# Filler matmuls on the tensor engine during the prologue and first tile

A Trainium2 kernel in raw Bass, reviewed for correctness before it was run.

## The reference

~~~python
import numpy as np
import jax
import jax.numpy as jnp
def _softmax(x, axis=-1):
    return jax.nn.softmax(x, axis=axis)
def _gelu(x):
    return jax.nn.gelu(x, approximate=True)
def _silu(x):
    return jax.nn.silu(x)
def _sigmoid(x):
    return jax.nn.sigmoid(x)
def _layernorm(x, axis=-1, eps=1e-05):
    m = jnp.mean(x, axis=axis, keepdims=True)
    v = jnp.var(x, axis=axis, keepdims=True)
    return (x - m) / jnp.sqrt(v + eps)
def _scatter_add(tgt, idx, src, axis=0):
    return tgt.at[idx].add(src)
def _segment_sum(src, seg, n):
    return jax.ops.segment_sum(src, seg, n)
kernel_name = 'mk_vit_tower_d1_tok_img4096_r4_1325e6'
def setup_inputs(seed: int=0):
    np.random.seed(seed)
    _w = jnp.asarray
    def _rec_inputs():
        import jax
        import jax.numpy as jnp
        _rk = jax.random.key(seed)
        x = -0.0064186 + 0.999588 * jax.random.normal(jax.random.fold_in(_rk, 1), (16, 128, 64, 2), jnp.float32)
        return x
    x = _rec_inputs()
    def _L0_tok_setup():
        import jax, jax.numpy as jnp
        import numpy as np
        import math
        H, N, C, L_VAL = (128, 64, 1, 1024)
        EPS = 1e-07
        def _reciprocal(x, epsilon):
            xc = jnp.conj(x)
            return xc / (x * xc + epsilon)
        key = jax.random.key(seed)
        k1, k2, k3 = jax.random.split(key, 3)
        log_dt = math.log(0.001) + jax.random.uniform(k1, (H,), dtype=jnp.float32) * (math.log(0.1) - math.log(0.001))
        log_dt = jnp.tile(log_dt[:, None], (1, 2))
        lam_im = jax.random.normal(k2, (N,), dtype=jnp.float32)
        Lambda = jnp.stack([-0.5 * jnp.ones((N,), jnp.float32), lam_im], axis=-1)
        W = jax.random.normal(k3, (C, H, N, 2), dtype=jnp.float32)
        return {'log_dt': log_dt, 'Lambda': Lambda, 'W': W, 'L': L_VAL}
    _L0_tok_all = _L0_tok_setup()
    _L0_tok_in = {k: v for k, v in _L0_tok_all.items() if k in ('log_dt', 'Lambda')}
    del _L0_tok_all
    def _L0_attn_setup():
        import jax, jax.numpy as jnp
        import numpy as np
        BLOCK_H = 32
        BLOCK_W = 32
        N_FEAT = 1024
        K_FEAT = 1024
        key = jax.random.key(seed)
        k1, k2, k3 = jax.random.split(key, 3)
        data = jax.random.normal(k1, (4, 256, K_FEAT), dtype=jnp.float32)
        weight = jax.random.normal(k2, (N_FEAT, K_FEAT), dtype=jnp.float32) * 0.02
        nb, kb = (N_FEAT // BLOCK_H, K_FEAT // BLOCK_W)
        block_pattern = jax.random.randint(k3, (nb, kb), 0, 2, dtype=jnp.int32)
        mask = jnp.repeat(jnp.repeat(block_pattern, BLOCK_H, axis=0), BLOCK_W, axis=1)
        return {'data': data, 'weight': weight, 'mask': mask}
    _L0_attn_all = _L0_attn_setup()
    _L0_attn_in = {k: v for k, v in _L0_attn_all.items() if k in ('weight', 'mask')}
    del _L0_attn_all
    def _L0_ffn_setup():
        import jax, jax.numpy as jnp
        import numpy as np
        def sparsemax(z):
            E = z.shape[-1]
            z_sorted = -jnp.sort(-z, axis=-1)
            z_cum = jnp.cumsum(z_sorted, axis=-1)
            k = jnp.arange(1, E + 1, dtype=z.dtype)
            support = 1.0 + k * z_sorted > z_cum
            k_z = jnp.sum(support, axis=-1, keepdims=True)
            tau_sum = jnp.take_along_axis(z_cum, k_z.astype(jnp.int32) - 1, axis=-1)
            tau = (tau_sum - 1.0) / k_z.astype(z.dtype)
            return jnp.maximum(z - tau, 0.0)
        key = jax.random.key(seed)
        ks = jax.random.split(key, 6)
        B, S, D_IN, D_OUT, E, R = (8, 512, 1024, 1024, 8, 16)
        x = jax.random.normal(ks[0], (B, S, D_IN), dtype=jnp.float32)
        W_base = jax.random.normal(ks[1], (D_OUT, D_IN), dtype=jnp.float32) * D_IN ** (-0.5)
        b_base = jax.random.normal(ks[2], (D_OUT,), dtype=jnp.float32) * 0.01
        W_router = jax.random.normal(ks[3], (E, D_IN), dtype=jnp.float32) * D_IN ** (-0.5)
        b_router = jnp.zeros((E,), dtype=jnp.float32)
        lora_A = jax.random.normal(ks[4], (E, D_IN, R), dtype=jnp.float32) * D_IN ** (-0.5)
        lora_B = jnp.zeros((E, R, D_OUT), dtype=jnp.float32)
        return {'x': x, 'W_base': W_base, 'b_base': b_base, 'W_router': W_router, 'b_router': b_router, 'lora_A': lora_A, 'lora_B': lora_B}
    _L0_ffn_all = _L0_ffn_setup()
    _L0_ffn_in = {k: v for k, v in _L0_ffn_all.items() if k in ('W_base', 'b_base', 'W_router', 'b_router', 'lora_A', 'lora_B')}
    del _L0_ffn_all
    return {'x': x, 'L0_tok_log_dt': _L0_tok_in['log_dt'], 'L0_tok_Lambda': _L0_tok_in['Lambda'], 'L0_attn_weight': _L0_attn_in['weight'], 'L0_attn_mask': _L0_attn_in['mask'], 'L0_ffn_W_base': _L0_ffn_in['W_base'], 'L0_ffn_b_base': _L0_ffn_in['b_base'], 'L0_ffn_W_router': _L0_ffn_in['W_router'], 'L0_ffn_b_router': _L0_ffn_in['b_router'], 'L0_ffn_lora_A': _L0_ffn_in['lora_A'], 'L0_ffn_lora_B': _L0_ffn_in['lora_B']}
def reference(x, L0_tok_log_dt, L0_tok_Lambda, L0_attn_weight, L0_attn_mask, L0_ffn_W_base, L0_ffn_b_base, L0_ffn_W_router, L0_ffn_b_router, L0_ffn_lora_A, L0_ffn_lora_B):
    import jax
    import jax.numpy as jnp
    def _L0_tok_ref(log_dt, Lambda, W, L):
        import jax, jax.numpy as jnp
        import numpy as np
        import math
        H, N, C, L_VAL = (128, 64, 1, 1024)
        EPS = 1e-07
        def _reciprocal(x, epsilon):
            xc = jnp.conj(x)
            return xc / (x * xc + epsilon)
        Lam = Lambda[:, 0] + 1j * Lambda[:, 1]
        Wc = W[..., 0] + 1j * W[..., 1]
        dt = jnp.exp(log_dt)
        dt_Lambda = dt[:, None, 0] * Lambda[None, :, 0] + 1j * (dt[:, None, 1] * Lambda[None, :, 1])
        pos = jnp.arange(L, dtype=jnp.float32)
        gt0 = (Lam.real > 0).astype(dt_Lambda.real.dtype)
        P_max = jax.lax.stop_gradient(dt_Lambda * (gt0 * (L - 1)))
        dt_Lambda_neg = dt_Lambda * (1 - 2 * gt0)
        num = jnp.exp(dt_Lambda_neg) - 1
        den = jnp.exp(dt_Lambda_neg * L) - 1
        Wc = Wc * num * _reciprocal(den * Lam, EPS)
        P = dt_Lambda[..., None] * pos - P_max[..., None]
        K = jnp.einsum('chn,hnl->chl', Wc, jnp.exp(P))
        return K.real.astype(jnp.float32)
    def _L0_attn_ref(data, weight, mask):
        import jax, jax.numpy as jnp
        import numpy as np
        BLOCK_H = 32
        BLOCK_W = 32
        N_FEAT = 1024
        K_FEAT = 1024
        N, K = weight.shape
        nb, kb = (N // BLOCK_H, K // BLOCK_W)
        block_mask = mask.reshape(nb, BLOCK_H, kb, BLOCK_W).astype(jnp.float32).sum(axis=(1, 3)) > 0
        elem_mask = jnp.repeat(jnp.repeat(block_mask, BLOCK_H, axis=0), BLOCK_W, axis=1)
        w_masked = weight * elem_mask.astype(weight.dtype)
        out = jnp.einsum('bsk,nk->bsn', data, w_masked)
        return out
    def _L0_ffn_ref(x, W_base, b_base, W_router, b_router, lora_A, lora_B):
        import jax, jax.numpy as jnp
        import numpy as np
        def sparsemax(z):
            E = z.shape[-1]
            z_sorted = -jnp.sort(-z, axis=-1)
            z_cum = jnp.cumsum(z_sorted, axis=-1)
            k = jnp.arange(1, E + 1, dtype=z.dtype)
            support = 1.0 + k * z_sorted > z_cum
            k_z = jnp.sum(support, axis=-1, keepdims=True)
            tau_sum = jnp.take_along_axis(z_cum, k_z.astype(jnp.int32) - 1, axis=-1)
            tau = (tau_sum - 1.0) / k_z.astype(z.dtype)
            return jnp.maximum(z - tau, 0.0)
        base_out = jnp.einsum('bsd,od->bso', x, W_base) + b_base
        logits = jnp.einsum('bsd,ed->bse', x, W_router) + b_router
        weights = sparsemax(logits)
        h = jnp.einsum('bsd,edr->bser', x, lora_A)
        expert_out = jnp.einsum('bser,bse,ero->bso', h, weights, lora_B)
        return base_out + expert_out
    h = _L0_tok_ref(L0_tok_log_dt, L0_tok_Lambda, x, 1024)
    h = h + _L0_attn_ref(_layernorm(h, axis=-1), L0_attn_weight, L0_attn_mask)
    h = h + _L0_ffn_ref(_layernorm(h, axis=-1), L0_ffn_W_base, L0_ffn_b_base, L0_ffn_W_router, L0_ffn_b_router, L0_ffn_lora_A, L0_ffn_lora_B)
    return h
_drawn_inputs = setup_inputs
def setup_inputs(seed=0):
    import zlib
    import numpy as np
    out = dict(_drawn_inputs(seed))
    spreads = {'L0_ffn_b_router': (0.0, 0.344), 'L0_ffn_lora_B': (0.0, 0.1)}
    factors = {'L0_ffn_b_base': 6.447}
    for name, (base, spread) in spreads.items():
        noise = np.random.default_rng([zlib.crc32(name.encode()), seed]).standard_normal(out[name].shape)
        drawn = base * np.exp(spread * noise) if base else spread * noise
        out[name] = jnp.asarray(drawn.astype(out[name].dtype))
    for name, factor in factors.items():
        out[name] = (out[name] * factor).astype(out[name].dtype)
    return out
~~~

## The kernel before

This version passed the check below.

Parts that the change does not touch are left out, as marked.

~~~python
import concourse.bass as bass
from concourse import mybir
from contextlib import ExitStack
C, H, N, L = 16, 128, 64, 1024
E, R = 8, 16
P = 128
HT = P // C
TILES = H // HT
KC = L // P
HALF = 512
NA, NB1, NB0 = 8, 8, 16
NM = NA + NB0 + NB1
SA, SB0, SB1 = slice(0, NA), slice(NA, NA + NB0), slice(NA + NB0, NM)
CAT = E * R + E
NWT = L // P
LN_EPS, REC_EPS = 1e-5, 1e-7
K_ID, K_BLK, K_MUL, K_OFF, K_COL = 0, P, 2 * P, 2 * P + NM, 2 * P + 2 * NM
COL_G, COL_H, COL_S, COL_NS, COL_BX, COL_BY, COL_HALF, COL_BQ, COL_EPS = range(9)
K_ALL = K_COL + 9
ROUND = 12582912.0
TWO_PI = 6.28318500518798828125
INV_TWO_PI = 0.15915494309189535
LOG2E, LN2_HI, LN2_LO = 1.4426950408889634, 0.693359375, -2.12194440054690583e-4
DT_STEPS = 14
ROUNDS = (slice(0, 2 * HT), slice(2 * HT, H))
ARG_STEPS, Q_NORM, Q_STEPS = 2, 10, 12
# ... lines 27 to 43 left out
def build_vit_tower(nc, x, log_dt, lam, w_attn, mask, w_base, b_base, w_router, b_router, lora_a, lora_b,
                    consts, out):
    F, FR, I32, BF = mybir.dt.float32, mybir.dt.float32r, mybir.dt.int32, mybir.dt.bfloat16
    ALU, ACT, AX = mybir.AluOpType, mybir.ActivationFunctionType, mybir.AxisListType
    with ExitStack() as ctx:
        def sb(name, shape, dt=F):
            return ctx.enter_context(nc.sbuf_tensor(name, shape, dt))
        def sb_twice(raw_name, raw_shape, raw_dt, name, shape):
            with nc.sbuf_tensor(raw_name, raw_shape, raw_dt) as raw:
                pass
            return raw, sb(name, shape, FR)
        def ps(name, shape):
            return ctx.enter_context(nc.psum_tensor(name, shape, F))
        def sem(name):
            return ctx.enter_context(nc.semaphore(name))
# ... lines 59 to 68 left out
        dt_k, dt_r, dt_p, dt_w = (sb(n, [P, 2]) for n in ("dt_k", "dt_r", "dt_p", "dt_w"))
        kst = sb("kst", [P, K_ALL])
        lam_sb = sb("lam_sb", [P, 2])
        dec, turn = sb("dec", [P, H]), sb("turn", [P, H])
# ... lines 73 to 98 left out
        gs, tau = sb("gs", [P, 6, E]), sb("tau", [P, 1])
        cat = sb("cat", [P, CAT])
        wa_sum, wa_neg = sb("wa_sum", [P, NWT]), sb("wa_neg", [P, NWT])
        mask_sum = sb("mask_sum", [P, NWT, L // 32])
        acc_a = ps("acc_a", [P, L])
        acc_b = ps("acc_b", [P, L])
        turnp = ps("turnp", [P, L])
        small = ps("small", [P, HALF])
        xps = ps("xps", [P, HALF])
        consts_in, ldt_in, lam_in, bias_in, biasr_in, lora_in, lorb_in, rt_in, x_in = (sem(n) for n in (
            "consts_in", "ldt_in", "lam_in", "bias_in", "biasr_in", "lora_in", "lorb_in", "rt_in", "x_in"))
        wa_in = [sem(f"wa_in{j}") for j in range(NWT)]
        wb_in = [sem(f"wb_in{j}") for j in range(NWT)]
        mask_in = [sem(f"mask_in{j}") for j in range(NWT)]
        out_stored = [sem("out_stored0"), sem("out_stored1")]
        dt_step, dt_t, turn_step, arg_step, arg_a, arg_f = (sem(n) for n in (
            "dt_step", "dt_t", "turn_step", "arg_step", "arg_a", "arg_f"))
        tanh_done, half_sines, tanh_step, tanh_reciprocal, qstep, norm_reciprocal, q_ready = (sem(n) for n in (
            "tanh_done", "half_sines", "tanh_step", "tanh_reciprocal", "qstep", "norm_reciprocal", "q_ready"))
        mask_summed, blk_ready = sem("mask_summed"), sem("blk_ready")
        wa_masked, wa_mean, wa_centred, wa_t, wa_high, wa_copied, wa_low = (sem(n) for n in (
            "wa_masked", "wa_mean", "wa_centred", "wa_t", "wa_high", "wa_copied", "wa_low"))
        wa_low_direct, wa_mean_last, wa_centred_last = (sem(n) for n in (
            "wa_low_direct", "wa_mean_last", "wa_centred_last"))
        wb_t, wb_high, wb_low = (sem(n) for n in ("wb_t", "wb_high", "wb_low"))
        rt_t, rt_copied, cat_hi, cat_lo = (sem(n) for n in ("rt_t", "rt_copied", "cat_hi", "cat_lo"))
        lorb_hi, lorb_lo = sem("lorb_hi"), sem("lorb_lo")
        x_twice, w_ready, tab_chain, tab_exponent, tab_phase, tab_exp, tab_sin = (sem(n) for n in (
            "x_twice", "w_ready", "tab_chain", "tab_exponent", "tab_phase", "tab_exp", "tab_sin"))
        v_chain, b_chain, v_ready, b_ready = sem("v_chain"), sem("b_chain"), sem("v_ready"), sem("b_ready")
        k_out = sem("k_out")
        rows_out = nc.dram_tensor("rows_out", (4, 32, L), F, kind="Internal").ap()
        kt_ready, kt_hi, kt_lo, kt_turned, h1_in, h1_summed, h1_stat, h1_dev = (sem(n) for n in (
            "kt_ready", "kt_hi", "kt_lo", "kt_turned", "h1_in", "h1_summed", "h1_stat", "h1_dev"))
        attn_ready, rs1_chain, h2_ready, h2_mean, h2_centred, h2_square, h2_dev, rs2_chain = (sem(n) for n in (
            "attn_ready", "rs1_chain", "h2_ready", "h2_mean", "h2_centred", "h2_square", "h2_dev", "rs2_chain"))
        h2t_ready, h2t_hi, h2t_lo, cat_ready, gate_chain, hw_ready = (sem(n) for n in (
            "h2t_ready", "h2t_hi", "h2t_lo", "cat_ready", "gate_chain", "hw_ready"))
        hwt_ready, hwt_hi, hwt_lo, ffn_ready, bias_added, out_ready = (sem(n) for n in (
            "hwt_ready", "hwt_hi", "hwt_lo", "ffn_ready", "bias_added", "out_ready"))
        mean_added = sem("mean_added")
        ident = kst[:, K_ID:K_ID + P]
        def col(i):
            return kst[:, K_COL + i:K_COL + i + 1]
        flat = lambda b: b[:, :, :, :].rearrange("p x y z -> p (x y z)")
        wa_rows = [wa_raw[:, j, :] for j in range(NWT)]
        wb_rows = [wb_raw[:, j, :] for j in range(NWT)]
        mask_rows = [mask_raw[:, j, :] for j in range(NWT)]
        rt_rows = E * KC
        rt_stage = hw_sb[0:rt_rows, :, :].rearrange("p e r -> p (e r)")
        cat_raw = wr_raw[:, :, 1, :]
        slot = [b[:, 2 * H * i:2 * H * (i + 1)].rearrange("p (s h) -> p s h", s=2)
                for b in (lb_raw, bias) for i in range(4)]
        def block_bank(j):
            bank = acc_a[:, HALF:L] if j % 2 else acc_a[:, 0:HALF] if j < NWT // 2 else small
            return bank[:, 0:L // 32]
        BY_POOL = (1, 3, 5)
        CENTRE_LAST = 4
        HK = KC // 2
        def raw_half(i):
            return wa_raw[:, i // 2, (i % 2) * HALF:(i % 2 + 1) * HALF]
        def half_bank(i):
            return acc_b[:, (i % 2) * HALF:(i % 2 + 1) * HALF]
        def raws(n):
            return sum(2 for j in BY_POOL if j < n // 2) + (n % 2 if n // 2 in BY_POOL else 0)
        def half_of(w, i):
            return w[:, i // 2, (i % 2) * HK:(i % 2 + 1) * HK, :].rearrange("p k n -> p (k n)")
        G, Q, HG = 4, 4, HT // 4
        kt_pairs = turnp[:, :].rearrange("p (g a x) -> p g a x", g=G, a=NA)
        v_second = turnp[:, :].rearrange("p (h a c) -> p h a c", h=HT, a=NA)
        def by_pair(v):
            return v[:, :, :].rearrange("p a (g x) -> p g a x", g=G)
        def turned_of(t):
            return tmp[:, :] if not later(t, 2) else flat(b_sb)
        h_n = lambda v, n: v.rearrange("p (h n) -> p h n", n=n)
        two_h_n = lambda v, n: v.rearrange("p (i h n) -> p i h n", i=2, n=n)
        spare, spare_lo = h2[0], x1_raw
        u_1, er_1 = h_n(spare[:, 0:HT * NM], NM), h_n(spare[:, HT * NM:2 * HT * NM], NM)
        xy_1, pp_1, qq_1 = (two_h_n(spare[:, a:b], n) for a, b, n in (
            (HALF, HALF + 2 * HT * NA, NA), (HALF + 2 * HT * NA, HALF + 4 * HT * NA, NB1),
            (HALF + 4 * HT * NA, HALF + 4 * HT * NA + 2 * HT * NB0, NB0)))
        g_1, h_1 = (h_n(spare_lo[:, i * HT * (NA + NB0):(i + 1) * HT * (NA + NB0)], NA + NB0) for i in range(2))
        k_1 = h_n(spare_lo[:, 0:HT * NM], NM)
        a_1 = h_n(spare_lo[:, HALF:HALF + HT * NB1], NB1)
        x_v = x.rearrange("c (t h) n r -> t h c (n r)", h=HT)
        out_v = out.rearrange("c (t h) l -> t h c l", h=HT)
        lora_v = lora_a.rearrange("e (k p) r -> k p e r", p=P)
        LOOP = range(2, TILES - 4)
        def steps(eng, step):
            with eng.Fori(0, len(LOOP) // 2) as i:
                for u in range(2):
                    step(i * 2 + (LOOP.start + u), (LOOP.start + u) % 2)
            for t in range(LOOP.stop, TILES):
                step(t, t % 2)
        def whole(b):
            return b[:, :, :, :]
        def phases_of(t):
            return (u_1, k_1, g_1, h_1, a_1) if at(t, 1) else (u_t[:, :, :], k_t, g_t, h_t, a_t[:, :, :])
        def er_of(t):
            return er_1 if at(t, 1) else er_t[:, :, :]
        def sines_of(t):
            return (xy_1, pp_1, qq_1) if at(t, 1) else (whole(xy), whole(pp), whole(qq))
        def b_factors(t, i):
            _, p_, q_ = sines_of(t)
            return (p_[:, i].unsqueeze(3).to_broadcast([P, HT, NB1, NB0]),
                    q_[:, i].unsqueeze(2).to_broadcast([P, HT, NB1, NB0]))
        def b_terms(b):
            return b[:, :].rearrange("p (h x y) -> p h x y", h=HT, x=NB1)
        def real(t):
            return not isinstance(t, int) or 0 <= t < TILES
        def later(t, first):
            return not isinstance(t, int) or t >= first
        def at(t, n):
            return isinstance(t, int) and t == n
        def x2_of(t):
            return (x1_hi, x1_lo) if at(t, TILES - 1) else (x2_hi, x2_lo)
        def x1_of(t):
            return (x2_hi, x2_lo) if at(t, 0) else (x1_hi, x1_lo)
        block = ctx.enter_context(nc.Block())
        @block.sync
        def _(sp):
            def load_x(t):
                if later(t, 1):
                    sp.wait_ge(x_twice, t)
                sp.dma_start(xn[:, :, :].rearrange("p n r -> p (n r)"), x_v[t]).then_inc(x_in, 16)
            def k_rows(t):
                sp.wait_ge(kt_turned, t + 1)
                if at(t, 1):
                    sp.wait_ge(h2_ready, t)
                for q in range(Q):
                    sp.dma_start(rows_out[:, :, q * 256:(q + 1) * 256].rearrange("g r x -> r g x"),
                                 turned_of(t)[q * 32:(q + 1) * 32, :].rearrange("r (g x) -> r g x", g=G)).then_inc(k_out, 16)
                sp.wait_ge(k_out, (t + 1) * 16 * Q)
                sp.dma_start(h1[:, :], rows_out.rearrange("g r l -> (g r) l")).then_inc(h1_in, 16)
            sp.dma_start(ldt[:, :], log_dt).then_inc(ldt_in, 16)
            sp.dma_start(kst[:, :], consts).then_inc(consts_in, 16)
            for j in range(NWT):
                sp.dma_start(mask_rows[j], mask[j * P:(j + 1) * P, :]).then_inc(mask_in[j], 16)
                sp.dma_start(wa_rows[j], w_attn[j * P:(j + 1) * P, :]).then_inc(wa_in[j], 16)
            load_x(1)
            for j in range(NWT):
                sp.dma_start(wb_rows[j], w_base[j * P:(j + 1) * P, :]).then_inc(wb_in[j], 16)
            for k in range(KC):
                sp.dma_start(cat_raw[:, k, 0:E * R].rearrange("p (e r) -> p e r", e=E), lora_v[k]).then_inc(lora_in, 16)
            load_x(2)
            sp.dma_start(bias_r[:, :], b_router.partition_broadcast(P)).then_inc(biasr_in, 16)
            k_rows(0)
            k_rows(1)
            sp.wait_ge(q_ready, len(ROUNDS))
            sp.dma_start(lb_raw[:, :], lora_b.rearrange("e r l -> (e r) l")).then_inc(lorb_in, 16)
            sp.dma_start(bias[:, :], b_base.partition_broadcast(P)).then_inc(bias_in, 16)
            load_x(3)
            k_rows(2)
            load_x(4)
            def store(t, par, cols=slice(0, L)):
                sp.dma_start(out_v[t][:, :, cols], h2[par][:, cols]).then_inc(out_stored[par], 16)
            sp.wait_ge(out_ready, 1)
            store(0, 0)
            def step(t, par):
                if real(t + 3):
                    load_x(t + 3)
                if real(t + 1):
                    k_rows(t + 1)
                sp.wait_ge(out_ready, t)
                store(t - 1, 1 - par)
            steps(sp, step)
            for n in range(2):
                sp.wait_ge(out_ready, TILES + n)
                store(TILES - 1, 1, slice(n * HALF, (n + 1) * HALF))
            sp.wait_ge(out_stored[0], 8 * TILES)
            sp.wait_ge(out_stored[1], 8 * TILES + 16)
        @block.tensor
        def _(pe):
            def block_sums(j):
                pe.wait_ge(mask_summed, j + 1)
                if j >= 2:
                    pe.wait_ge(wa_masked, j - 1)
                pe.matmul(block_bank(j), kst[:, K_BLK:K_BLK + P], mask_sum[:, j, :],
                          start=True, stop=True).then_inc(blk_ready, 1)
            def dt_transposes():
                pe.wait_ge(consts_in, 16)
                pe.wait_ge(dt_step, DT_STEPS)
                for r in range(2):
                    mm = pe.transpose(small[:, r * P:(r + 1) * P], dt_p[:, r:r + 1].to_broadcast([P, P]), ident)
                mm.then_inc(dt_t, 1)
            def wa_transposes(j):
                if j < CENTRE_LAST:
                    pe.wait_ge(wa_centred, j + 1)
                else:
                    pe.wait_ge(wa_centred_last, j + 1 - CENTRE_LAST)
                for i in (2 * j, 2 * j + 1):
                    if i >= 2:
                        pe.wait_ge(wa_high, i - 1)
                        if (i - 2) // 2 in BY_POOL:
                            pe.wait_ge(wa_copied, raws(i - 1))
                        else:
                            pe.wait_ge(wa_low_direct, i - 1 - raws(i - 1))
                    for k in range(HK):
                        every_eighth = wa_rows[j].rearrange("p (n k) -> p k n", k=KC)[:, i % 2 * HK + k, :]
                        mm = pe.transpose(half_bank(i)[:, k * P:(k + 1) * P], every_eighth, ident)
                    mm.then_inc(wa_t, 1)
            def wa_rows_ready(n):
                pe.wait_ge(wa_high, 2 * n)
                pe.wait_ge(wa_low, raws(2 * n) // 2)
                pe.wait_ge(wa_low_direct, 2 * n - raws(2 * n))
            def wb_half(i):
                j = i // 2
                if i >= 2:
                    pe.wait_ge(wb_high, i - 1)
                    pe.wait_ge(wb_low, i - 1)
                else:
                    pe.wait_ge(wa_high, 2 * NWT)
                    pe.wait_ge(wa_copied, raws(2 * NWT))
                    pe.wait_ge(wa_low_direct, 2 * NWT - raws(2 * NWT))
                pe.wait_ge(wb_in[j], 16)
                for k in range(HK):
                    c = (i % 2 * HK + k) * P
                    mm = pe.transpose(half_bank(i)[:, k * P:(k + 1) * P], wb_rows[j][:, c:c + P], ident)
                mm.then_inc(wb_t, 1)
            def x_transposes(t):
                pe.wait_ge(x_twice, t + 1)
                if later(t, 1):
                    pe.wait_ge(v_ready, t)
                for r in range(2):
                    mm = pe.transpose(xps[:, r * P:(r + 1) * P], xd[:, r, :, :].rearrange("p d n -> p (d n)"), ident)
                mm.then_inc(w_ready, 1)
            def k_transposed(t):
                pe.wait_ge(v_ready, t + 1)
                pe.wait_ge(b_ready, t + 1)
                if later(t, 1):
                    pe.wait_ge(kt_turned, t)
                for h in range(HT):
                    mm = pe.matmul(kt_pairs[:, h // HG, :, h % HG * C:(h % HG + 1) * C],
                                   b_sb[:, h, :, :].rearrange("p x y -> p (x y)"),
                                   v_sb[:, h, :, :], start=True, stop=True)
                mm.then_inc(kt_ready, 1)
            def h2_transposes(t, par):
                pe.wait_ge(h2_centred, t + 1)
                for k in range(KC):
                    mm = pe.transpose(turnp[:, k * P:(k + 1) * P], h2[par][:, k * P:(k + 1) * P], ident)
                mm.then_inc(h2t_ready, 1)
            def product_part(acc, n, a, w, k, first, last):
                cols = acc[:, n * HALF:(n + 1) * HALF].rearrange("p (j n) -> p j n", n=P)
                rows = w[:, n * HK:(n + 1) * HK, k, :] if k is not None else \
                    w[:, n * HALF:(n + 1) * HALF].rearrange("p (j n) -> p j n", n=P)
                return pe.matmul(cols, a, rows, start=first, stop=last)
            def product(acc, hi, lo, w_hi, w_lo, k, first, last, halves=(0, 1)):
                for a, w in ((hi, w_hi), (hi, w_lo), (lo, w_hi)):
                    for n in halves:
                        mm = product_part(acc, n, a, w, k, first and a is hi and w is w_hi, last and a is lo)
                return mm
            def first_attention(n, chunks, beside=None):
                for k in chunks:
                    mm = product(acc_a, x2_hi[:, k, :], x2_lo[:, k, :], wa_hi, wa_lo, k, k == 0, k == KC - 1, (n,))
                    if n == 1 and k == KC - 1:
                        mm.then_inc(attn_ready, 1)
                    if beside is not None and k in beside:
                        wb_half(beside[k])
            def lora_router(t):
                x_hi, x_lo = x2_of(t)
                for k in range(KC):
                    pe.matmul(small[:, 0:2 * CAT], x_hi[:, k, :], wr[:, k, :, :].rearrange("p s n -> p (s n)"),
                              start=k == 0, stop=False)
                    mm = pe.matmul(small[:, 0:CAT], x_lo[:, k, :], wr[:, k, 0, :], start=False, stop=k == KC - 1)
                mm.then_inc(cat_ready, 1)
            def gated_transpose(t):
                pe.wait_ge(hw_ready, t + 1)
                pe.transpose(small[:, 0:P], hw_sb[:, :, :].rearrange("p e r -> p (e r)"), ident).then_inc(hwt_ready, 1)
            def base(t, k, halves=(0, 1)):
                x_hi, x_lo = x2_of(t)
                product(acc_b, x_hi[:, k, :], x_lo[:, k, :], wb_hi, wb_lo, k, k == 0, False, halves)
            def experts(halves=(0, 1)):
                product(acc_b, hw_hi[:, :], hw_lo[:, :], lb_hi, lb_lo, None, False, True, halves).then_inc(ffn_ready, 1)
            def attention(t, k):
                mm = product(acc_a, x1_hi[:, k, :], x1_lo[:, k, :], wa_hi, wa_lo, k, k == 0, k == KC - 1)
                if k == KC - 1:
                    mm.then_inc(attn_ready, 1)
            def step(t, par):
                pe.wait_ge(kt_turned, t + 1)
                h2_transposes(t - 1, 1 - par)
                pe.wait_ge(kt_lo, t + 1)
                for k in range(KC):
                    attention(t, k)
                pe.wait_ge(h2t_lo, t)
                if real(t + 1):
                    k_transposed(t + 1)
                pe.wait_ge(hwt_lo, t - 1)
                lora_router(t - 1)
                pe.wait_ge(out_ready, t - 1)
                for k in range(KC):
                    if k == 2 and real(t + 2):
                        x_transposes(t + 2)
                    if k == KC // 2 and at(t, TILES - 1):
                        h2_transposes(t, par)
                    if k == KC - 3:
                        gated_transpose(t - 1)
                    base(t - 1, k)
                pe.wait_ge(hwt_lo, t)
                experts()
            dt_transposes()
            block_sums(0)
            block_sums(1)
            wa_transposes(0)
            x_transposes(0)
            block_sums(2)
            wa_transposes(1)
            block_sums(3)
            wa_transposes(2)
            block_sums(4)
            k_transposed(0)
            wa_transposes(3)
            block_sums(5)
            block_sums(6)
            block_sums(7)
            wa_transposes(4)
            x_transposes(1)
            wa_transposes(5)
            pe.wait_ge(kt_lo, 1)
            wa_rows_ready(NWT // 2)
            first_attention(0, range(0, 2))
            wa_transposes(6)
            first_attention(0, range(2, 4))
            wa_transposes(7)
            first_attention(0, range(4, 6))
            pe.wait_ge(rt_in, 16)
            pe.transpose(small[:, HALF - rt_rows:HALF], rt_stage, ident[0:rt_rows, 0:rt_rows]).then_inc(rt_t, 1)
            x_transposes(2)
            wb_half(0)
            wb_half(1)
            first_attention(0, range(6, KC))
            k_transposed(1)
            wa_rows_ready(NWT)
            first_attention(1, range(KC), {0: 2, 2: 3, 3: 4, 4: 5, 6: 6, 7: 7})
            wb_half(8)
            pe.wait_ge(h2_ready, 1)
            pe.wait_ge(kt_lo, 2)
            half = {1: 9, 2: 10, 3: 11, 4: 12, 5: 13, 6: 14}
            for k in range(KC):
                attention(1, k)
                if k == KC // 2 - 1:
                    pe.wait_ge(kt_turned, 2)
                    h2_transposes(0, 0)
                if k in half:
                    wb_half(half[k])
            wb_half(15)
            pe.wait_ge(h2t_lo, 1)
            pe.wait_ge(cat_lo, 1)
            lora_router(0)
            pe.wait_ge(wb_high, 2 * NWT)
            pe.wait_ge(wb_low, 2 * NWT)
            for k in range(KC):
                if k == KC // 2:
                    k_transposed(2)
                if k == KC - 3:
                    x_transposes(3)
                if k == KC - 2:
                    gated_transpose(0)
                base(0, k)
            pe.wait_ge(lorb_lo, 1)
            pe.wait_ge(hwt_lo, 1)
            experts()
            steps(pe, step)
            pe.wait_ge(h2t_lo, TILES)
            pe.wait_ge(hwt_lo, TILES - 1)
            lora_router(TILES - 1)
            pe.wait_ge(out_ready, TILES - 1)
            for k in range(KC):
                base(TILES - 1, k, (0,))
            for k in range(KC // 2):
                base(TILES - 1, k, (1,))
            gated_transpose(TILES - 1)
            for k in range(KC // 2, KC):
                base(TILES - 1, k, (1,))
            pe.wait_ge(hwt_lo, TILES)
            experts((0,))
            experts((1,))
        @block.scalar
        def _(act):
            def q_tanh(r):
                hs = ROUNDS[r]
                act.wait_ge(arg_a, r + 1)
                act.activation(slot[5][:, :, hs], slot[1][:, :, hs], ACT.Tanh, scale=0.5).then_inc(tanh_done, 1)
            def q_sines(r):
                hs = ROUNDS[r]
                act.wait_ge(arg_f, r + 1)
                act.activation(slot[6][:, :, hs], slot[2][:, :, hs], ACT.Sin, scale=TWO_PI)
                act.activation(slot[7][:, :, hs], slot[2][:, :, hs], ACT.Sin, scale=TWO_PI / 2).then_inc(half_sines, 1)
            def wa_centre(j):
                act.wait_ge(wa_masked, j + 1)
                act.activation(wa_neg[:, j:j + 1], wa_sum[:, j:j + 1], ACT.Copy, scale=-1.0 / L).then_inc(wa_mean, 1)
                act.wait_ge(wa_mean, j + 1)
                act.activation(wa_rows[j], wa_rows[j], ACT.Identity, bias=wa_neg[:, j:j + 1]).then_inc(wa_centred, 1)
            def wa_copies(j):
                for i in (2 * j, 2 * j + 1):
                    act.wait_ge(wa_t, i + 1)
                    act.activation(half_of(wa_hi, i), half_bank(i), ACT.Copy).then_inc(wa_high, 1)
                if j in BY_POOL:
                    for i in (2 * j, 2 * j + 1):
                        act.activation(raw_half(i), half_bank(i), ACT.Copy).then_inc(wa_copied, 1)
            def wb_highs(i):
                act.wait_ge(wb_t, i + 1)
                if i == 0:
                    act.wait_ge(mask_summed, NWT)
                act.activation(half_of(wb_hi, i), half_bank(i), ACT.Copy).then_inc(wb_high, 1)
            def x_rows_twice(t):
                act.wait_ge(x_in, t * 16 + 16)
                if later(t, 1):
                    act.wait_ge(w_ready, t)
                for r in range(2):
                    op = act.activation(xd[:, r, :, :], xn[:, :, r].unsqueeze(1).to_broadcast([P, 2, N]), ACT.Copy)
                op.then_inc(x_twice, 1)
            def exponentials(t):
                act.wait_ge(tab_exponent, t + 1)
                act.activation(er_of(t), er_of(t), ACT.Exp).then_inc(tab_exp, 1)
            def sines(t):
                act.wait_ge(tab_phase, t + 1)
                if later(t, 2):
                    act.wait_ge(b_ready, 1 if at(t, 2) else t)
                u, _, g, h, a = phases_of(t)
                xy_, p_, q_ = sines_of(t)
                act.activation(xy_[:, 0], g[:, :, 0:NA], ACT.Sin, scale=-TWO_PI, bias=col(COL_BX))
                act.activation(xy_[:, 1], h[:, :, 0:NA], ACT.Sin, scale=col(COL_S), bias=col(COL_BY))
                act.activation(p_[:, 0], a, ACT.Sin, scale=-TWO_PI, bias=col(COL_HALF))
                act.activation(p_[:, 1], u[:, :, SB1], ACT.Sin, scale=col(COL_S))
                act.activation(q_[:, 0], g[:, :, NA:NA + NB0], ACT.Sin, scale=col(COL_S), bias=col(COL_BX))
                act.activation(q_[:, 1], h[:, :, NA:NA + NB0], ACT.Sin, scale=col(COL_NS), bias=col(COL_BQ))\
                    .then_inc(tab_sin, 1)
            def exp_and_sin(t):
                exponentials(t)
                sines(t)
            def k_high(t):
                act.wait_ge(kt_ready, t + 1)
                if later(t, 2):
                    act.wait_ge(attn_ready, t)
                act.activation(by_pair(x1_of(t)[0]), kt_pairs, ACT.Copy).then_inc(kt_hi, 1)
            def h2_centre(t, par):
                s = st2[:, par, :]
                act.wait_ge(h2_ready, t + 1)
                act.activation(s[:, 1:2], s[:, 0:1], ACT.Copy, scale=-1.0 / L).then_inc(h2_mean, 1)
                act.wait_ge(h2_mean, t + 1)
                act.activation(h2[par][:, :], h2[par][:, :], ACT.Identity, bias=s[:, 1:2]).then_inc(h2_centred, 1)
            def h2_deviation(t, par):
                s = st2[:, par, :]
                act.wait_ge(h2_centred, t + 1)
                act.activation(junk[:, :], h2[par][:, :], ACT.Square, accum_out=s[:, 2:3]).then_inc(h2_square, 1)
                act.wait_ge(h2_square, t + 1)
                act.activation(s[:, 3:4], s[:, 2:3], ACT.Sqrt, scale=1.0 / L, bias=col(COL_EPS)).then_inc(h2_dev, 1)
            def k_sum(t):
                act.wait_ge(h1_in, (t + 1) * 16)
                if later(t, 1):
                    act.wait_ge(rs1_chain, t * 4)
                act.activation(junk[:, :], h1[:, :], ACT.Copy, accum_out=st1[:, 0:1]).then_inc(h1_summed, 1)
            def k_deviation(t):
                act.wait_ge(h1_summed, t + 1)
                act.activation(st1[:, 1:2], st1[:, 0:1], ACT.Copy, scale=-1.0 / L).then_inc(h1_stat, 1)
                act.wait_ge(h1_stat, t * 2 + 1)
                act.activation(junk[:, :], h1[:, :], ACT.Square, bias=st1[:, 1:2], accum_out=st1[:, 2:3]).then_inc(h1_stat, 1)
                act.wait_ge(h1_stat, t * 2 + 2)
                act.activation(st1[:, 3:4], st1[:, 2:3], ACT.Sqrt, scale=1.0 / L, bias=col(COL_EPS)).then_inc(h1_dev, 1)
            def h2_high(t):
                act.wait_ge(h2t_ready, t + 1)
                act.activation(x2_of(t)[0][:, :, :].rearrange("p k n -> p (k n)"), turnp[:, :], ACT.Copy)\
                    .then_inc(h2t_hi, 1)
            def gated_high(t):
                act.wait_ge(hwt_ready, t + 1)
                act.activation(hw_hi[:, :], small[:, 0:P], ACT.Copy).then_inc(hwt_hi, 1)
            def step(t, par):
                act.wait_ge(ffn_ready, t - 1)
                h2_high(t - 1)
                k_sum(t)
                k_deviation(t)
                if real(t + 2):
                    x_rows_twice(t + 2)
                    exp_and_sin(t + 2)
                if real(t + 1):
                    k_high(t + 1)
                h2_centre(t, par)
                h2_deviation(t, par)
                gated_high(t - 1)
            act.dma_start(lam_sb[0:N, :], lam).then_inc(lam_in, 16)
            act.dma_start(lam_sb[N:P, :], lam).then_inc(lam_in, 16)
            act.dma_start(xn[:, :, :].rearrange("p n r -> p (n r)"), x_v[0]).then_inc(x_in, 16)
            act.dma_start(rt_stage, w_router.rearrange("e (k p) -> (e k) p", p=P)).then_inc(rt_in, 16)
            act.wait_ge(ldt_in, 16)
            act.activation(junk[:, 0:1], ldt[:, 0:1], ACT.Exp)
            act.wait_ge(consts_in, 16)
            wa_centre(0)
            x_rows_twice(0)
            q_tanh(0)
            exponentials(0)
            q_sines(0)
            sines(0)
            wa_copies(0)
            sines(1)
            q_sines(1)
            wa_centre(1)
            wa_copies(1)
            wa_centre(2)
            wa_copies(2)
            wa_centre(3)
            x_rows_twice(1)
            q_tanh(1)
            exponentials(1)
            k_high(0)
            wa_copies(3)
            wa_copies(4)
            wa_copies(5)
            wa_copies(6)
            x_rows_twice(2)
            wa_copies(7)
            wb_highs(0)
            wb_highs(1)
            k_high(1)
            for i in range(2, 6):
                wb_highs(i)
            k_sum(0)
            k_deviation(0)
            wb_highs(6)
            wb_highs(7)
            act.wait_ge(lora_in, 16 * KC)
            act.wait_ge(rt_copied, 1)
            act.activation(wr[:, :, 0, :], cat_raw, ACT.Copy).then_inc(cat_hi, 1)
            wb_highs(8)
            exponentials(2)
            h2_centre(0, 0)
            wb_highs(9)
            wb_highs(10)
            sines(2)
            wb_highs(11)
            wb_highs(12)
            h2_high(0)
            for i in range(13, 2 * NWT):
                wb_highs(i)
            k_sum(1)
            k_deviation(1)
            h2_deviation(0, 0)
            act.wait_ge(lorb_in, 16)
            act.activation(lb_hi[:, :], lb_raw[:, :], ACT.Copy).then_inc(lorb_hi, 1)
            x_rows_twice(3)
            exp_and_sin(3)
            k_high(2)
            gated_high(0)
# ... lines 641 to 747 left out
        def _(dve):
# ... lines 749 to 769 left out
            def signs():
# ... lines 771 to 776 left out
                dve.wait_ge(turn_step, 2)
                dve.scalar_tensor_tensor(mul[:, :], kst[:, K_OFF:K_OFF + NM], neg_gt[:, 0:1], kst[:, K_MUL:K_MUL + NM],
                                         ALU.mult, ALU.add)
            def dec_and_turn():
# ... lines 781 to 861 left out
            def table_v(t):
                def w(r):
                    rows = xps[:, r * P:(r + 1) * P].rearrange("p (h c) -> p h c", c=C)
                    return rows.unsqueeze(2).to_broadcast([P, HT, NA, C])
                def u(i):
# ... lines 867 to 1071 left out
_INS = ['x', 'L0_tok_log_dt', 'L0_tok_Lambda', 'L0_attn_weight', 'L0_attn_mask', 'L0_ffn_W_base', 'L0_ffn_b_base',
        'L0_ffn_W_router', 'L0_ffn_b_router', 'L0_ffn_lora_A', 'L0_ffn_lora_B']
def kernel(**inputs):
# ... lines 1075 to 1083 left out
    for name, a in arrays.items():
        args.append(nc.dram_tensor(name, a.shape, _mybir.dt.from_np(a.dtype), kind="ExternalInput").ap())
    out = nc.dram_tensor("out", (C, H, L), _mybir.dt.float32, kind="ExternalOutput").ap()
# ... lines 1087 to 1089 left out
~~~

## The change

The tensor engine's clock drops when its array sits idle, and the prologue leaves gaps while weights are masked, centred and copied. The change adds `keep_clock(n)`, which issues `n` throwaway fp32 matmuls of the identity against the constants into the half of `xps` that holds no data. Calls are placed ahead of the waits where the engine would idle, so that the real transposes and products that follow run at the higher clock. No result is read and no semaphore is added.

~~~diff
--- before.py
+++ after.py
@@ -280,8 +280,11 @@
                 pe.wait_ge(dt_step, DT_STEPS)
                 for r in range(2):
                     mm = pe.transpose(small[:, r * P:(r + 1) * P], dt_p[:, r:r + 1].to_broadcast([P, P]), ident)
                 mm.then_inc(dt_t, 1)
+            def keep_clock(n):
+                for _ in range(n):
+                    pe.matmul(xps[:, 2 * P:4 * P], ident, kst[:, 0:2 * P], start=True, stop=True)
             def wa_transposes(j):
                 if j < CENTRE_LAST:
                     pe.wait_ge(wa_centred, j + 1)
                 else:
@@ -402,17 +405,21 @@
             x_transposes(0)
             block_sums(2)
             wa_transposes(1)
             block_sums(3)
+            keep_clock(3)
             wa_transposes(2)
             block_sums(4)
+            keep_clock(4)
             k_transposed(0)
+            keep_clock(2)
             wa_transposes(3)
             block_sums(5)
             block_sums(6)
             block_sums(7)
             wa_transposes(4)
             x_transposes(1)
+            keep_clock(6)
             wa_transposes(5)
             pe.wait_ge(kt_lo, 1)
             wa_rows_ready(NWT // 2)
             first_attention(0, range(0, 2))
@@ -428,9 +435,11 @@
             first_attention(0, range(6, KC))
             k_transposed(1)
             wa_rows_ready(NWT)
             first_attention(1, range(KC), {0: 2, 2: 3, 3: 4, 4: 5, 6: 6, 7: 7})
+            keep_clock(4)
             wb_half(8)
+            keep_clock(2)
             pe.wait_ge(h2_ready, 1)
             pe.wait_ge(kt_lo, 2)
             half = {1: 9, 2: 10, 3: 11, 4: 12, 5: 13, 6: 14}
             for k in range(KC):
@@ -451,8 +460,9 @@
                     k_transposed(2)
                 if k == KC - 3:
                     x_transposes(3)
                 if k == KC - 2:
+                    keep_clock(7)
                     gated_transpose(0)
                 base(0, k)
             pe.wait_ge(lorb_lo, 1)
             pe.wait_ge(hwt_lo, 1)
~~~

## The check

The check is the build for the chip, then a run in the instruction-level simulator with its race detector on. The run must end, and the outputs must be finite and agree with the reference within bounds. The ways it can end:

A. it passes
B. a data race: two accesses to the same memory (SBUF, PSUM or DRAM) that nothing orders, a PSUM bank conflict among them
C. a semaphore race: a wait that different increments can meet, or an increment or clear that is not ordered with a wait and can change what the wait sees
D. deadlock or hang: instructions wait on each other for ever, whether the build finds the cycle, the simulator stops, or the run times out
E. NaN or inf turns up in an output or on the way
F. wrong values: finite, but they differ from the reference by more than the check allows
G. a read of memory that was never written or still holds another tile's data, or an access out of bounds
H. the build refuses the kernel: no space, an operand or instruction that the hardware rules do not allow, or a check of the builder such as low-precision accumulation
I. the chip stops the program with an error

## The review, before the run

**What the new code touches.** `keep_clock` runs `pe.matmul(xps[:, 2 * P:4 * P], ident, kst[:, 0:2 * P], start=True, stop=True)`. It has no wait before it and no increment after it.

**Operands: safe.**
- `ident` and `kst[:, 0:2 * P]` lie inside `kst`.
- `dt_transposes` is first on this queue and waits `consts_in` for 16, so both are loaded. `K_BLK` starts at `P`, so the 256 columns are the identity and the block matrix.
- The output is 256 fp32 columns inside one bank. Both inputs are fp32, as in `block_sums`. Shapes are legal.

**Semaphores and hang: safe.** No count changes. The filler cannot block, so it adds no cycle of waits.

**Values: safe by address.**
- `x_transposes` writes `xps[:, r * P:(r + 1) * P]` for r = 0 and 1, which is columns 0 to 255. The filler writes 256 to 511.
- `table_v` reads `xps[:, r * P:(r + 1) * P]`, so it never reads the filler's columns.
- `start=True` clears written-bits over the whole bank but keeps the data. Nothing accumulates in `xps`, and the second transpose of each pair already follows the first into that bank.

**The bank: doubtful.**
- `xps = ps("xps", [P, HALF])` is 512 fp32 per partition, exactly one 2 KiB bank. Both halves therefore share the bank, on all 128 partitions.
- The Trainium skill's PSUM page states that a TensorE write and a VectorE read of one bank and quadrant collide even at disjoint columns, so the guard must go by bank. The free half of `xps` is not a free place to write.
- The other buffers give no spare bank: `acc_a`, `acc_b` and `turnp` take two each, `small` and `xps` one each, which makes eight.

**Who reads that bank, and what orders it.** `table_v(t)` on the vector engine reads it after `w_ready`. Its own signal back to PE is `v_ready`. `x_transposes` respects this with `pe.wait_ge(v_ready, t)`. Taking the call sites in turn:
- `keep_clock(3)` and `keep_clock(4)` come after `x_transposes(0)` and before `k_transposed(0)`, the first wait on `v_ready` for 1. They are ordered only if the hidden vector program places `table_v(0)` ahead of increments that PE waits on, such as `wa_masked` or `wa_low_direct`. This cannot be settled from the shown lines.
- `keep_clock(2)` after `k_transposed(0)` is safe. `v_ready` has reached 1, and `x_transposes(1)` has not been issued.
- `keep_clock(6)` directly follows `x_transposes(1)`. That call's last transpose increments `w_ready` to 2, which releases `table_v(1)`. PE then writes the same bank six times with no wait. No line orders the vector read with those writes; the next `v_ready` wait, for 2, comes later in `x_transposes(2)`.
- `keep_clock(4)` and `keep_clock(2)` around `wb_half(8)` follow `x_transposes(2)`. `k_transposed(1)` waits for `v_ready` 2 only, so `table_v(2)` may be reading. The wait for 3 is in `k_transposed(2)`, later.
- `keep_clock(7)` at `k == KC - 2` follows `x_transposes(3)` at `KC - 3`. Only `base(0, KC - 3)` lies between, and it has no wait. `table_v(3)` is free to read at that moment.

**How the older code treats banks.** It keeps engines apart by whole bank. `block_bank` alternates banks and waits `wa_masked`. `half_bank` waits for both readers of the half two steps earlier. The last tile splits `experts` by bank. The filler is the exception, so a bank-level checker that accepted the older kernel should object here.

**Least trust:** `keep_clock(6)` after `x_transposes(1)`, closely followed by `keep_clock(7)` after `x_transposes(3)`. The way it could pass is a detector that compares only byte ranges, or one that requires overlap in time and happens to see none.

Chances: A 0.20, B 0.73, C 0.01, D 0.01, E 0.01, F 0.01, G 0.01, H 0.01, I 0.01.

Forecast: B.

## The result

The version failed with a data race.

~~~text
PsumBankConflict: PSUM bank conflict (core 0): DVE READ(xps) and the earlier PE WRITE(xps) both use PSUM bank 7, partitions 0-31, and nothing orders them: the earlier instruction is PE instruction #27 and engine DVE is only synchronized with PE instructions through #24. Two engines may not access one 2048-byte PSUM bank within the same 32-partition quadrant at the same time, reads included and whether or not their bytes overlap (here partitions 0-127 on PE and 0-127 on DVE): the bank is one single-ported RAM per partition and the hardware does not arbitrate. On trn2 the NEFF runs to completion and NRT reports TRAINIUM_NC_ERROR_TYPE_PSUM_COLLISION (NRT_EXEC_COMPLETED_WITH_ERR, code 1004), a colliding read can return corrupted data and a colliding Activation or DVE write is mostly dropped; measured for every pairing of a PE write, an Activation read or write and a DVE read or write in one block, clean across quadrants and across banks. Order the two with a semaphore wait, or put them on different banks. (neuron-cc's scheduler fences such pairs, in a pass concourse does not run; Tile serializes the accesses to each PSUM bank.)
Prior Instruction I-269 :  PE Matmult out=[dt.float32@xps_set+256:[[512, 128], [1, 256]]] in=[dt.float32@kst_set:[[329, 128], [1, 256]], dt.float32@kst_set:[[329, 128], [1, 128]]] start_tensor_calc=True stop_tensor_calc=True tile_size=(128, 128) tile_position=(0, 0) 
Current Instruction I-2503 : DVE TensorTensor wait:S[v_chain]>=3 out=[dt.float32@v_sb_set:[[1024, 128], [1, 1024]]] in=[dt.float32@xps_set:[[512, 128], [16, 8], [0, 8], [1, 16]], dt.float32@u12_set:[[128, 128], [1, 64], [0, 16]]] op=AluOpType.mult 
~~~

## The repair

A later version passed the same check. Against the failing version:

~~~diff
--- before.py
+++ after.py
@@ -275,21 +275,21 @@
                     pe.wait_ge(wa_masked, j - 1)
                 pe.matmul(block_bank(j), kst[:, K_BLK:K_BLK + P], mask_sum[:, j, :],
                           start=True, stop=True).then_inc(blk_ready, 1)
             def dt_transposes():
                 pe.wait_ge(consts_in, 16)
                 pe.wait_ge(dt_step, DT_STEPS)
                 for r in range(2):
                     mm = pe.transpose(small[:, r * P:(r + 1) * P], dt_p[:, r:r + 1].to_broadcast([P, P]), ident)
                 mm.then_inc(dt_t, 1)
-            def keep_clock(n):
+            def keep_clock(bank, n):
                 for _ in range(n):
-                    pe.matmul(xps[:, 2 * P:4 * P], ident, kst[:, 0:2 * P], start=True, stop=True)
+                    pe.matmul(bank[:, 2 * P:4 * P], ident, kst[:, 0:2 * P], start=True, stop=True)
             def wa_transposes(j):
                 if j < CENTRE_LAST:
                     pe.wait_ge(wa_centred, j + 1)
                 else:
                     pe.wait_ge(wa_centred_last, j + 1 - CENTRE_LAST)
                 for i in (2 * j, 2 * j + 1):
                     if i >= 2:
                         pe.wait_ge(wa_high, i - 1)
                         if (i - 2) // 2 in BY_POOL:
@@ -400,51 +400,53 @@
                 experts()
             dt_transposes()
             block_sums(0)
             block_sums(1)
             wa_transposes(0)
             x_transposes(0)
             block_sums(2)
             wa_transposes(1)
             block_sums(3)
-            keep_clock(3)
+            pe.wait_ge(wa_masked, 3)
+            keep_clock(acc_a, 3)
             wa_transposes(2)
             block_sums(4)
-            keep_clock(4)
+            keep_clock(acc_a, 4)
             k_transposed(0)
-            keep_clock(2)
+            keep_clock(acc_a, 2)
             wa_transposes(3)
             block_sums(5)
             block_sums(6)
             block_sums(7)
             wa_transposes(4)
             x_transposes(1)
-            keep_clock(6)
+            keep_clock(acc_a, 6)
             wa_transposes(5)
             pe.wait_ge(kt_lo, 1)
             wa_rows_ready(NWT // 2)
             first_attention(0, range(0, 2))
             wa_transposes(6)
             first_attention(0, range(2, 4))
             wa_transposes(7)
             first_attention(0, range(4, 6))
             pe.wait_ge(rt_in, 16)
             pe.transpose(small[:, HALF - rt_rows:HALF], rt_stage, ident[0:rt_rows, 0:rt_rows]).then_inc(rt_t, 1)
             x_transposes(2)
             wb_half(0)
             wb_half(1)
             first_attention(0, range(6, KC))
             k_transposed(1)
             wa_rows_ready(NWT)
             first_attention(1, range(KC), {0: 2, 2: 3, 3: 4, 4: 5, 6: 6, 7: 7})
-            keep_clock(4)
+            pe.wait_ge(kt_turned, 2)
+            keep_clock(turnp, 4)
             wb_half(8)
-            keep_clock(2)
+            keep_clock(turnp, 2)
             pe.wait_ge(h2_ready, 1)
             pe.wait_ge(kt_lo, 2)
             half = {1: 9, 2: 10, 3: 11, 4: 12, 5: 13, 6: 14}
             for k in range(KC):
                 attention(1, k)
                 if k == KC // 2 - 1:
                     pe.wait_ge(kt_turned, 2)
                     h2_transposes(0, 0)
                 if k in half:
@@ -455,19 +457,19 @@
             lora_router(0)
             pe.wait_ge(wb_high, 2 * NWT)
             pe.wait_ge(wb_low, 2 * NWT)
             for k in range(KC):
                 if k == KC // 2:
                     k_transposed(2)
                 if k == KC - 3:
                     x_transposes(3)
                 if k == KC - 2:
-                    keep_clock(7)
+                    keep_clock(xps, 7)
                     gated_transpose(0)
                 base(0, k)
             pe.wait_ge(lorb_lo, 1)
             pe.wait_ge(hwt_lo, 1)
             experts()
             steps(pe, step)
             pe.wait_ge(h2t_lo, TILES)
             pe.wait_ge(hwt_lo, TILES - 1)
             lora_router(TILES - 1)
~~~

## Why

**The fault.** `keep_clock` writes `xps[:, 2 * P:4 * P]`, and `table_v` on the vector engine reads `xps[:, r * P:(r + 1) * P]`, r = 0 and 1. The columns are disjoint. But `xps = ps("xps", [P, HALF])` is 512 fp32 per partition, which is one whole bank, so both halves are one resource. The filler also carries no increment, and no wait was placed before it at any call site.

**Which call.** Count matmuls and transposes in PE order from one:
- `dt_transposes`: 1 and 2.
- `block_sums(0)` and `block_sums(1)`: 3 and 4.
- `wa_transposes(0)`: 5 to 12.
- `x_transposes(0)`: 13 and 14.
- `block_sums(2)`: 15.
- `wa_transposes(1)`: 16 to 23.
- `block_sums(3)`: 24.
- `keep_clock(3)`: 25 to 27.

The message names "PE instruction #27", the last filler of the first call. It says DVE is synchronized "only" through #24, which is `block_sums(3)` with its `blk_ready` increment. Counting from zero would make #24 a filler, which signals nothing, so counting from one is the reading that fits.

The vector instruction multiplies from `xps_set` at offset 0 with steps 16, 0 and 1. That is `w(0)` of `table_v`. It must be tile 0, because `x_transposes(1)` comes on PE long after #24.

**The order of events.** The filler came first and the read second. `w_ready` for tile 0 is signalled by #14, and `blk_ready` brings the vector engine's knowledge up to #24. The next PE increment after the filler is `wa_t` in `wa_transposes(2)`. The vector engine had not taken a wait that covers it when it read the bank. In the other direction, PE's first wait on `v_ready` is in `k_transposed(0)`, after the filler. So nothing orders #27 and the read.

**What the repair does.** For the reported pair, `pe.wait_ge(wa_masked, 3)` and `keep_clock(acc_a, 3)` are the cure, together with the new `bank` parameter. Columns 256 to 511 of `acc_a` lie in its first bank. `block_bank` puts only blocks 0 and 2 there; blocks 4 and 6 go to `small`, and odd blocks to the second bank. After three `wa_masked` increments, block 2 has been used. The bank's next use is `first_attention`, on the same PE queue, with a starting matmul. The wait is the one `block_sums(4)` already makes, now also made earlier. This is a real separation, not a silenced check.

The other calls moved to `acc_a`, and those moved to `turnp` behind `pe.wait_ge(kt_turned, 2)`, have nothing to do with the reported pair. They change places that the failing run never reached or did not report. The old `keep_clock(2)` after `k_transposed(0)` was ordered on `xps` anyway, by `v_ready` before it and `w_ready` after it.

`keep_clock(xps, 7)` is the same code as before, and it passed. On PE it is followed at once by `gated_transpose(0)`, which increments `hwt_ready`. A vector wait on that ahead of `table_v(3)` would order the pair, but the vector lines are left out.

**Not settled.** The evidence does not show whether the calls of 4 and 6 fillers in the prologue, or the pair around `wb_half(8)`, would have conflicted on `xps`. Moving only the first call was not run.

## On a chip

It can, when the filler and the vector read overlap in time: the Trainium skill's PSUM page reports that a TensorE write and a VectorE read in one bank and quadrant raise the collision error even at disjoint columns, and that the read mostly returns wrong data. Such a read can put wrong values into `v_sb`, and a run in which the error is raised ends with status 1004; near the edge of the overlap the page reports wrong data even without the error. Whether the two overlap here on a real chip is a matter of timing that no run shows.

## The review in hindsight

The forecast and the cause were right. The deciding step was that "Both halves therefore share the bank, on all 128 partitions", joined to the rule that disjoint columns do not help.

The report came from `keep_clock(3)`, which the review left open, while it trusted `keep_clock(6)` and `keep_clock(7)` least. A report from the earlier site does not show whether `keep_clock(6)` would have conflicted. Two steps of the review were incomplete.

For the early calls it wrote "They are ordered only if the hidden vector program places `table_v(0)` ahead". That considers only read before write. The run had the write first, and that direction needs a PE increment after the filler which the vector engine is ordered after. The visible code already showed that the filler has none of its own and that the next is `wa_t`. Whether the vector engine waits for that ahead of `table_v(0)` is again in the hidden lines, so leaving these calls open was right.

For the last call it wrote "`table_v(3)` is free to read at that moment." The repaired version keeps that call on `xps` and passes. The visible `gated_transpose(0)` right behind it signals `hwt_ready`, a possible order that the review did not weigh.

## What to carry to other kernels

When filler or warm-up matmuls are added, treat every PSUM bank they write as wholly in use: unused columns of a bank that another engine reads are not free. Check both directions for each call site: PE must have waited for the last reader or writer on another engine, and the next one must be ordered after a PE increment that comes after the filler. A filler without an increment is covered by a later signal on the same queue, from a matmul, a transpose or an explicit drain, and an increment on a trailing nop with no wait or drain in between does not show that the filler has completed. Look for a bank whose last user on another engine has signalled, with PE having waited for that signal, and whose next user is PE itself. Check too that the filler overwrites no live data and that no accumulation group is open in the bank, since `start=True` clears the written-bits of the whole bank.
